# A change to a kernel

A Trainium2 kernel in raw Bass. Each change is traced through the code before it is run; then its result is given, and at the end why.

## The inputs

The reference program's inputs, by name, type and shape:

~~~text
x: float32 [6250, 128]
src: int32 [200000]
dst: int32 [200000]
L0_gnn_W1: float32 [128, 128]
L0_gnn_b1: float32 [128]
L0_gnn_W2: float32 [128, 128]
L0_gnn_b2: float32 [128]
L1_gnn_W_neigh: float32 [128, 128]
L1_gnn_b_neigh: float32 [128]
L1_gnn_W_edge: float32 [128, 256]
L1_gnn_b_edge: float32 [128]
L1_gnn_W_lin: float32 [128, 256]
L1_gnn_b_lin: float32 [128]
~~~

## The kernel

This version passes the check below. Parts that the changes do not touch are left out, as marked.

~~~python
from contextlib import ExitStack
import concourse.bass as bass
from concourse import mybir
P = 128
N_NODES, N_EDGES, D = 6250, 200000, 128
NB = -(-N_NODES // P)
LAST = N_NODES - (NB - 1) * P
G = 4
NG = -(-NB // G)
NBP = NG * G
GC = G * P
CH = 7
NCH = NB // CH
# ... lines 14 to 22 left out
def gnn(nc, x, src, dst, W1, b1, W2, b2, Wn, bn, We, be, Wl, bl, out):
    f32, bf16, i32, u8 = mybir.dt.float32, mybir.dt.bfloat16, mybir.dt.int32, mybir.dt.uint8
# ... lines 25 to 28 left out
    ds = bass.ds
    adj = nc.dram_tensor("adj", (NG, NCH, P, CH, GC), bf16, kind="Internal").ap()
    rows = nc.dram_tensor("slot_rows", (2, NB, NB, P), u8, kind="Internal").ap()
# ... lines 32 to 34 left out
    with ctx:
        def sb(name, shape, dt, c=ctx):
            return c.enter_context(nc.sbuf_tensor(name, shape, dt))
        def ps(name, shape, c):
            return c.enter_context(nc.psum_tensor(name, shape, f32))
        def sem(name):
            return ctx.enter_context(nc.semaphore(name))
        def wait(eng, s, value):
            if not isinstance(value, int) or value > 0:
                eng.wait_ge(s, value)
        xN = sb("xN", [P, NBP, D], f32)
        hT = sb("hT", [P, NBP * P], f32)
        dinvT = sb("dinvT", [P, NBP * P], f32)
        tab = sb("tab", [P, NB, 2, NB], bf16)
# ... lines 49 to 70 stand in the diff
            idS = sb("idS", [P, NT], bf16, c0)
            idD = sb("idD", [P, NT], bf16, c0)
            iotaS = sb("iotaS", [P, NB, WIN], bf16, c0)
            iotaR = sb("iotaR", [P, P, WIN], bf16, c0)
            dbase = sb("dbase", [P, NB], f32, c0)
            c1 = ExitStack()
            with c1:
# ... lines 78 to 89 left out
                s_pre, s_edge, s_w, s_x, s_b = (sem(n) for n in ("s_pre", "s_edge", "s_w", "s_x", "s_b"))
                s_const, s_dvec, s_col, s_colps, s_colout = (
                    sem(n) for n in ("s_const", "s_dvec", "s_col", "s_colps", "s_colout"))
                s_wt, s_wtout, s_win, s_w2, s_w2out = (
                    sem(n) for n in ("s_wt", "s_wtout", "s_win", "s_w2", "s_w2out"))
                s_pool = sem("s_pool")
                with nc.Block() as block:
# ... lines 97 to 113 left out
                    def _(act):
# ... lines 115 to 127 left out
                        for t, (w, scale) in enumerate(((W12, 1.0), (W22, 2.0), (ber, 1.0))):
                            nc.scalar.activation(w[:, :], pW[0][:, t * D:(t + 1) * D], ACT.Copy,
                                                 scale=scale).then_inc(s_w2out, 1)
# ... lines 131 to 157 left out
                    def _(dve):
                        nc.vector.memset(eD[:, FULL_G, :], PAD_DST).then_inc(s_pre, 1)
                        nc.vector.memset(eS[:, FULL_G, :], 0).then_inc(s_pre, 1)
                        nc.vector.memset(xN[:, NB - 1:NBP, :], 0.0).then_inc(s_pre, 1)
                        dve.wait_ge(s_const, 7)
                        nc.vector.tensor_copy(idCol[:, :], idColF[:, :]).then_inc(s_dvec, 1)
# ... lines 164 to 174 left out
                        nc.vector.scalar_tensor_tensor(out=keyR[:, :, :], in0=blkD[:, :, :], scalar=float(NB),
                                                       in1=blkS[:, :, :], op0=ALU.mult,
                                                       op1=ALU.add).then_inc(s_dvec, 1)
# ... lines 178 to 180 left out
                        nc.vector.tensor_scalar(blkS[:, :, :].bitcast(f32), eS[:, :, :], 1.0, None,
                                                ALU.add).then_inc(s_dvec, 1)
                        nc.vector.tensor_scalar(blkD[:, :, :].bitcast(f32), eD[:, :, :], 1.0, None,
                                                ALU.add).then_inc(s_dvec, 1)
# ... lines 185 to 189 left out
                        nc.vector.tensor_reduce(lessN[:, :], less[:, :, :], axis=AX.X,
                                                op=ALU.add).then_inc(s_dvec, 1)
# ... lines 192 to 196 left out
                                nc.vector.tensor_copy(t[:, g * P:g * P + k],
                                                      pT[n % 4][:, 0:k]).then_inc(s_colout, 1)
                                n += 1
# ... lines 200 to 206 stand in the diff
                    @block.tensor
                    def _(pe):
                        pe.wait_ge(s_const, 4)
                        pe.wait_ge(s_w, 5 * 16)
                        for t, k in enumerate((0, 3, 4)):
                            nc.tensor.transpose(pW[t][:, 0:D], wld[:, k, :], ident[:, :]).then_inc(s_wt, 1)
                        pe.wait_ge(s_wtout, 3)
                        pe.wait_ge(s_b, 8 * 16)
                        nc.tensor.matmul(pW[0][:, 0:D], wld[:, 1, :], Wl2T[:, :], start=True, stop=True)
                        nc.tensor.matmul(pW[0][:, D:2 * D], wld[:, 2, :], Wl2T[:, :], start=True, stop=True)
                        nc.tensor.matmul(pW[0][:, 2 * D:3 * D], bec[:, 0:1].to_broadcast([P, P]), Wl2T[:, :],
                                         start=True, stop=True).then_inc(s_w2, 1)
                        n = 0
                        for t, r in enumerate((keyR[:, :, :], blkS[:, :, :].bitcast(f32),
                                               blkD[:, :, :].bitcast(f32))):
                            pe.wait_ge(s_dvec, 10)
                            for g in range(0, EG, 4):
                                if n >= 4:
                                    pe.wait_ge(s_colout, n - 3)
                                for k in range(min(4, EG - g)):
                                    last = nc.tensor.transpose(pT[n % 4][:, k * P:(k + 1) * P], r[:, g + k, :],
                                                               ident[:, :])
                                last.then_inc(s_colps, 1)
# ... lines 230 to 391 left out
                        def leave(b, p):
                            act.wait_ge(q_bkt, b + 1)
                            nc.scalar.activation(cntB[:, ds(b, 1), :], pB[:, 0:NB].unsqueeze(1),
                                                 ACT.Copy).then_inc(q_bktout, 1)
                            act.wait_ge(q_slot, b + 1)
                            nc.scalar.activation(tab[:, ds(b, 1)].rearrange("p o v s -> p (o v s)"),
                                                 pS[p][:, 0:2 * NB], ACT.Copy).then_inc(q_tab, 1)
# ... lines 399 to 415 left out
                        def save(b, p):
                            sp.wait_ge(q_rowout, b + 1)
                            for v in range(2):
                                sp.dma_start(rows[v][:, ds(b, 1), :].rearrange("s o r -> s (o r)"),
                                             rowS[p][v * NB:(v + 1) * NB, :]).then_inc(q_rowdma[p], 16)
# ... lines 421 to 442 left out
                            def add(g, p):
                                dve.wait_ge(n_ht, g + 1)
                                nc.vector.tensor_tensor(
                                    xN[:, ds(g * G, G), :], xN[:, ds(g * G, G), :],
                                    pH[p][:, :].rearrange("p (k d) -> p k d", d=D), ALU.add).then_inc(n_add, 1)
# ... lines 448 to 506 left out
                        def turn(g, p):
                            pe.wait_ge(n_xn, g + 1)
                            wait(pe, n_out, g - 1 + (NG if add_hT else 0))
                            for k in range(G):
                                last = nc.tensor.transpose(pN[p][:, k * P:(k + 1) * P], xn[p][:, k, :],
                                                           ident[:, :])
                            last.then_inc(n_tr, 1)
# ... lines 514 to 535 left out
                        def leave(g, p):
                            act.wait_ge(n_tr, g + 1)
                            nc.scalar.activation(hT[:, ds(g * GC, GC)], pN[p][:, :], ACT.Relu).then_inc(n_out, 1)
# ... lines 539 to 550 left out
            pD = ps("pD", [P, GC], ca)
# ... lines 552 to 564 left out
                    def hot(g, c, p, nj):
                        n = g * NCH + c
                        wait(dve, a_mm, (n - 1) * CH)
                        for j in range(nj):
                            for v in range(2):
                                last = nc.vector.tensor_tensor(
                                    ohe[p][:, j, v], iotaN[:, :, :],
                                    tab[:, ds(g * G + j, 1), v, c * CH:(c + 1) * CH].to_broadcast([P, P, CH]),
                                    ALU.is_equal)
                        last.then_inc(a_oh, 1)
                        if c == 2 and not (isinstance(g, int) and g == 0):
                            degrees(g - 1)
# ... lines 577 to 652 left out
                    def leave(g, c, p, nj):
                        n = g * NCH + c
                        wait(act, a_dma[p], (n - p) * 8)
                        wait(act, a_deg, n - 1)
                        for i in range(CH):
                            act.wait_ge(a_mm, n * CH + i + 1)
                            nc.scalar.activation(blk[p][:, i, 0:nj * P], pA[i][:, 0:nj * P], ACT.Copy,
                                                 accum_out=cntP[:, ds(g, 1), c * CH + i]).then_inc(a_ev, 1)
# ... lines 661 to 674 left out
                    def save(g, c, p, nj):
                        n = g * NCH + c
                        sp.wait_ge(a_ev, (n + 1) * CH)
                        sp.dma_start(adj[ds(g, 1), c, :, :, 0:nj * P].rearrange("o p i n -> (o p) i n"),
                                     blk[p][:, :, 0:nj * P]).then_inc(a_dma[p], 16)
# ... lines 680 to 700 left out
                def each(eng, body):
                    body(0, 0)
                    body(1, 1)
                    with eng.Fori(1, NG // 2) as i:
                        body(i * 2, 0)
                        body(i * 2 + 1, 1)
                    body(NG - 1, 0)
# ... lines 708 to 756 left out
        def gcn_block(name, bias):
            cg = ExitStack()
            with cg:
                ring = sb(name + "_ring", [P, NCH, CH, GC], bf16, cg)
                sc = [sb(f"{name}_sc{i}", [P, GC], f32, cg) for i in range(2)]
                pO = [ps(f"{name}_p{i}", [P, GC], cg) for i in range(2)]
# ... lines 763 to 766 left out
                def each(eng, body):
                    body(0, 0, G)
                    body(1, 1, G)
                    with eng.Fori(1, NG // 2) as i:
                        body(i * 2, 0, G)
                        body(i * 2 + 1, 1, G)
                    body(NG - 1, 0, 1)
                with nc.Block() as block:
# ... lines 775 to 786 left out
                    def _(pe):
                        flag = pe.value_load(ctl[0:1, FLAG:FLAG + 1], min_val=0, max_val=1)
                        def own(g, p, nj, start):
                            for k in range(nj):
                                for part in range(3):
                                    last = nc.tensor.matmul(
                                        pO[p][:, k * P:(k + 1) * P],
                                        gp[:, ds(g * G + k, 1), part, :].rearrange("p o d -> p (o d)"),
                                        identb[:, :], start=start and part == 0, stop=part == 2,
                                        skip_group_check=True)
                            return last
                        def add(g, p, nj):
                            wait(pe, g_sc, g - 1)
                            for c in range(NCH):
                                pe.wait_ge(g_in[c], g * 16 + 16)
                                for i in range(CH):
                                    for part in range(3):
                                        last = nc.tensor.matmul(
# ... lines 805 to 817 left out
                    def _(dve):
                        flag = dve.value_load(ctl[0:1, FLAG:FLAG + 1], min_val=0, max_val=1)
                        def scale(g, p, nj):
                            dve.wait_ge(g_mm, g + 1)
                            wait(dve, g_out, g - 1)
                            nc.vector.tensor_tensor(sc[p][:, 0:nj * P], pO[p][:, 0:nj * P],
                                                    dinvT[:, ds(g * GC, nj * P)], ALU.mult).then_inc(g_sc, 1)
# ... lines 825 to 847 left out
                    def _(act):
                        flag = act.value_load(ctl[0:1, FLAG:FLAG + 1], min_val=0, max_val=1)
                        def leave(g, p, nj):
                            act.wait_ge(g_sc, g + 1)
                            nc.scalar.activation(hT[:, ds(g * GC, nj * P)], sc[p][:, 0:nj * P], ACT.Relu,
                                                 bias=bias[:, 0:1]).then_inc(g_out, 1)
                        with act.If(flag > 0):
                            each(act, leave)
        table_block("t1", W1s)
        gcn_block("g1", b1c)
# ... lines 858 to 878 stand in the diff
                    @block.scalar
                    def _(act):
                        def copy(g, p):
                            wait(act, h_mm, g - 1)
                            nc.scalar.activation(hs[p][:, :], hT[:, ds(g * GC, GC)], ACT.Copy).then_inc(h_hs, 1)
                        def bias(g, p):
                            act.wait_ge(h_mm, g + 1)
                            wait(act, h_y, g - 1)
# ... lines 887 to 896 stand in the diff
                        def two(g):
                            copy(g + 1, 0)
                            bias(g, 1)
# ... lines 900 to 902 left out
                        with act.Fori(1, (NG - 3) // 2) as i:
# ... lines 904 to 907 left out
                    @block.tensor
                    def _(pe):
# ... lines 910 to 930 stand in the diff
                        through(0, 0)
                        def two(g):
# ... lines 933 to 937 left out
                        with pe.Fori(1, (NG - 3) // 2) as i:
                            two(i * 2 + 1)
                        mul(NG - 1, 0)
                        through(NG - 2, 1)
# ... lines 942 to 980 stand in the diff
                            leave(i * 2, 0)
                            leave(i * 2 + 1, 1)
                        leave(NG - 1, 0)
            posT = dinvT
# ... lines 985 to 1017 stand in the diff
                            load(0)
                            with sp.Fori(1, NB) as a:
                                load(a)
# ... lines 1021 to 1088 stand in the diff
                            nc.vector.tensor_copy(hT[:, :], sumT[:, :])
# ... lines 1090 to 1171 stand in the diff
            pO = [ps(f"f_p{i}", [P, GC], ch) for i in range(2)]
            f_in, f_mm, f_cb, f_u2, f_u3, f_dma0, f_dma1 = (
                sem("f_" + n) for n in ("in", "mm", "cb", "u2", "u3", "dma0", "dma1"))
            f_dma = (f_dma0, f_dma1)
            def each(eng, body):
                body(0, 0)
                body(1, 1)
                with eng.Fori(1, NB // 2) as i:
                    body(i * 2, 0)
                    body(i * 2 + 1, 1)
                body(NB - 1, 0)
            with nc.Block() as block:
                @block.scalar
                def _(act):
                    def load(b, p):
                        wait(act, f_mm, b - 1)
                        for k, t in enumerate((posT, hT)):
                            last = nc.scalar.activation(hb[p][:, k, :], t[:, ds(b * P, P)], ACT.Copy)
                        last.then_inc(f_in, 1)
                    each(act, load)
                @block.tensor
                def _(pe):
                    def mul(b, p):
# ... lines 1195 to 1201 stand in the diff
                def _(dve):
                    def leave(b, p):
                        dve.wait_ge(f_mm, b + 1)
                        wait(dve, f_u3, b - 1)
                        nc.vector.scalar_tensor_tensor(out=u2[p][:, :], in0=ber[:, :], scalar=cntN[:, ds(b, 1)],
                                                       in1=pO[p][:, 0:D], op0=ALU.mult,
                                                       op1=ALU.add).then_inc(f_u2, 1)
                        dve.wait_ge(f_u2, b + 1)
                        wait(dve, f_dma[p], (b - p) * 8)
                        nc.vector.scalar_tensor_tensor(out=u3[p][:, :], in0=u2[p][:, :], scalar=rcnt[:, ds(b, 1)],
                                                       in1=xN[:, ds(b, 1), :].rearrange("p o d -> p (o d)"),
                                                       op0=ALU.mult, op1=ALU.add).then_inc(f_u3, 1)
                    each(dve, leave)
                @block.sync
                def _(sp):
                    def save(b, p, n=P):
                        sp.wait_ge(f_u3, b + 1)
                        sp.dma_start(out[ds(b * P, n), :], u3[p][0:n, :]).then_inc(f_dma[p], 16)
# ... lines 1220 to 1241 left out
~~~

## The check

Each version is built for the chip and then run in the instruction-level simulator with its race detector on. The run must end, and the outputs must be finite and agree with the reference within bounds. A version can fail by a data race, a semaphore race, a deadlock, NaN or inf, wrong values, a read of memory that it has not written, or a refusal by the build. The simulator fills memory that was never written with NaN and refuses most reads of bytes that still belong to an earlier tile.

## Change 1, to the kernel above

~~~diff
--- before.py
+++ after.py
@@ -49,22 +49,22 @@
         cntN = sb("cntN", [P, NB], f32)
         ident = sb("ident", [P, P], f32)
         identb = sb("identb", [P, P], bf16)
-        onesb = sb("onesb", [P, P], bf16)
         onesf = sb("onesf", [P, P], f32)
         iotaN = sb("iotaN", [P, P, CH], bf16)
-        tri = sb("tri", [P, P], bf16)
         idCol = sb("idCol", [P, 1], f32)
         idColF = sb("idColF", [P, 1], i32)
-        W1s, W2s = sb("W1s", [P, D], f32), sb("W2s", [P, D], f32)
-        WnT, Wl1T, Wl2T = (sb(n, [P, D], f32) for n in ("WnT", "Wl1T", "Wl2T"))
-        W12, W22 = sb("W12", [P, D], f32), sb("W22", [P, D], f32)
+        WnT, Wl1T = (sb(n, [P, D], f32) for n in ("WnT", "Wl1T"))
+        Wout = sb("Wout", [P, 4, D], f32)
+        Wl2T, W12, W22, WD = (Wout[:, i, :] for i in range(4))
         b1c, b2c, bec, bnc = (sb(n, [P, 1], f32) for n in ("b1c", "b2c", "bec", "bnc"))
         bnr, blr, ber = (sb(n, [P, D], f32) for n in ("bnr", "blr", "ber"))
         epsC = sb("epsC", [P, 1], f32)
         ctl = sb("ctl", [1, 64], i32)
         FLAG = 60
-        cgp = ExitStack()
-        gp = sb("gp", [P, NBP, 3, D], bf16, cgp)
+        W1s, W2s = sb("W1s", [P, D], f32), sb("W2s", [P, D], f32)
+        onesb = sb("onesb", [P, P], bf16)
+        tri = sb("tri", [P, P], bf16)
+        gp = sb("gp", [P, NBP, 3, D], bf16)
         c0 = ExitStack()
         with c0:
             keyC = sb("keyC", [P, NT], f32, c0)
@@ -200,7 +200,7 @@
                         dve.wait_ge(s_win, 1)
                         nc.vector.tensor_copy(ctl[0:1, 0:NB], pW[1][0:1, 0:NB]).then_inc(s_dvec, 1)
                         dve.wait_ge(s_w2out, 2)
-                        nc.vector.scalar_tensor_tensor(out=W12[:, :], in0=W22[:, :], scalar=-0.5, in1=W12[:, :],
+                        nc.vector.scalar_tensor_tensor(out=WD[:, :], in0=W22[:, :], scalar=-0.5, in1=W12[:, :],
                                                        op0=ALU.mult, op1=ALU.add).then_inc(s_dvec, 1)
                         dve.wait_ge(s_dvec, 14)
                         dve.wait_ge(s_colout, n)
@@ -858,21 +858,21 @@
         table_block("t2", W2s)
         gcn_block("g2", b2c)
         norm_block("n2", True)
-        cgp.close()
         ch = ExitStack()
         with ch:
-            hp = sb("hp", [P, NBP, 2, D], f32r, ch)
             cnt1 = sb("cnt1", [P, NBP], f32, ch)
+            has = sb("has", [P, NBP], f32, ch)
             rcnt = sb("rcnt", [P, NBP], f32, ch)
             ci = ExitStack()
             with ci:
                 hs, hv, hw, zt = ([sb(f"h_{n}{i}", [P, GC], f32, ci) for i in range(2)]
                                   for n in ("hs", "hv", "hw", "zt"))
-                pG, pF, pZ, pY = ([ps(f"h_{n}{i}", [P, GC], ci) for i in range(2)]
-                                  for n in ("pg", "pf", "pz", "py"))
-                (h_c, h_hs, h_mm, h_y, h_v, h_hi, h_lo, h_t, h_t2, h_z, h_zz, h_w, h_ww) = (
-                    sem("h_" + n) for n in ("c", "hs", "mm", "y", "v", "hi", "lo", "t", "t2", "z", "zz", "w",
-                                            "ww"))
+                pF = [ps(f"h_pf{i}", [P, GC], ci) for i in range(2)]
+                pG, pZ = ps("h_pg", [P, GC], ci), ps("h_pz", [P, GC], ci)
+                pY = [ps(f"h_py{i}", [P, G, 2, D], ci) for i in range(2)]
+                (h_c, h_hs, h_mm, h_y, h_v, h_hi, h_rem, h_mid, h_lo, h_t, h_t2, h_z, h_zz, h_w) = (
+                    sem("h_" + n) for n in ("c", "hs", "mm", "y", "v", "hi", "rem", "mid", "lo", "t", "t2", "z",
+                                            "zz", "w"))
                 def four(t):
                     return t.rearrange("p (k d) -> p k d", d=D)
                 with nc.Block() as block:
@@ -887,10 +887,13 @@
                             nc.scalar.activation(hw[p][:, :], pF[p][:, :], ACT.Identity,
                                                  bias=bnc[:, 0:1]).then_inc(h_t, 1)
                             act.wait_ge(h_v, g + 1)
-                            nc.scalar.activation(hp[:, ds(g * G, G), 0, :], four(hv[p][:, :]),
+                            nc.scalar.activation(gp[:, ds(g * G, G), 0, :], four(hv[p][:, :]),
                                                  ACT.Copy).then_inc(h_hi, 1)
                             act.wait_ge(h_t, g + 1)
                             nc.scalar.activation(hT[:, ds(g * GC, GC)], hw[p][:, :], ACT.Copy).then_inc(h_t2, 1)
+                            act.wait_ge(h_rem, g + 1)
+                            nc.scalar.activation(gp[:, ds(g * G, G), 1, :], four(hv[p][:, :]),
+                                                 ACT.Copy).then_inc(h_mid, 1)
                         copy(0, 0)
                         copy(1, 1)
                         bias(0, 0)
@@ -910,21 +913,21 @@
                         def mul(g, p):
                             pe.wait_ge(h_hs, g + 1)
                             wait(pe, h_t, g - 1)
-                            wait(pe, h_v, g - 1)
-                            wait(pe, h_z, g - 1)
+                            wait(pe, h_v, g)
+                            wait(pe, h_z, g)
                             nc.tensor.matmul(pF[p][:, :], WnT[:, :], hs[p][:, :], start=True, stop=True)
                             for k in range(G):
                                 for o, W in ((pG, WnT), (pZ, Wl1T)):
-                                    last = nc.tensor.matmul(o[p][:, k * D:(k + 1) * D],
+                                    last = nc.tensor.matmul(o[:, k * D:(k + 1) * D],
                                                             hs[p][:, k * P:(k + 1) * P], W[:, :],
                                                             start=True, stop=True)
                             last.then_inc(h_mm, 1)
                         def through(g, p):
                             pe.wait_ge(h_t, g + 1)
-                            wait(pe, h_w, g - 1)
+                            wait(pe, h_w, 2 * g - 2)
                             for k in range(G):
-                                last = nc.tensor.matmul(pY[p][:, k * D:(k + 1) * D], hw[p][:, k * P:(k + 1) * P],
-                                                        Wl2T[:, :], start=True, stop=True)
+                                last = nc.tensor.matmul(pY[p][:, k, :, :], hw[p][:, k * P:(k + 1) * P],
+                                                        Wout[:, 0:2, :], start=True, stop=True)
                             last.then_inc(h_y, 1)
                         mul(0, 0)
                         mul(1, 1)
@@ -942,39 +945,48 @@
                         through(NG - 1, 0)
                     @block.vector
                     def _(dve):
-                        nc.vector.memset(cnt1[:, :], 1.0).then_inc(h_c, 1)
+                        nc.vector.memset(cnt1[:, :], 0.0).then_inc(h_c, 1)
                         dve.wait_ge(h_c, 1)
-                        nc.vector.tensor_scalar(cnt1[:, 0:NB], cntN[:, :], 1.0, None, ALU.max).then_inc(h_c, 1)
+                        nc.vector.tensor_copy(cnt1[:, 0:NB], cntN[:, :]).then_inc(h_c, 1)
                         dve.wait_ge(h_c, 2)
+                        nc.vector.tensor_scalar(has[:, :], cnt1[:, :], 1.0, None, ALU.min).then_inc(h_c, 1)
+                        dve.wait_ge(h_c, 3)
+                        nc.vector.tensor_scalar(cnt1[:, :], cnt1[:, :], 1.0, None, ALU.max).then_inc(h_c, 1)
+                        dve.wait_ge(h_c, 4)
                         nc.vector.reciprocal(rcnt[:, :], cnt1[:, :]).then_inc(h_c, 1)
-                        dve.wait_ge(h_c, 3)
+                        dve.wait_ge(h_c, 5)
+                        def add(g, p):
+                            nc.vector.tensor_tensor(xN[:, ds(g * G, G), :], xN[:, ds(g * G, G), :],
+                                                    four(zt[p][:, :]), ALU.add).then_inc(h_zz, 1)
                         def leave(g, p):
                             dve.wait_ge(h_mm, g + 1)
-                            wait(dve, h_hi, g - 1)
+                            wait(dve, h_mid, g - 1)
                             wait(dve, h_lo, g - 1)
-                            nc.vector.tensor_tensor(four(hv[p][:, :]), four(pG[p][:, :]),
+                            nc.vector.tensor_tensor(four(hv[p][:, :]), four(pG[:, :]),
                                                     bnr[:, :].unsqueeze(1).to_broadcast([P, G, D]),
                                                     ALU.add).then_inc(h_v, 1)
-                            wait(dve, h_zz, g - 1)
-                            nc.vector.tensor_tensor(four(zt[p][:, :]), four(pZ[p][:, :]),
+                            wait(dve, h_zz, 3 * g - 3)
+                            nc.vector.tensor_tensor(four(zt[p][:, :]), four(pZ[:, :]),
                                                     blr[:, :].unsqueeze(1).to_broadcast([P, G, D]),
                                                     ALU.add).then_inc(h_z, 1)
                             dve.wait_ge(h_z, g + 1)
-                            wait(dve, h_ww, g - 1)
-                            nc.vector.tensor_tensor(xN[:, ds(g * G, G), :], xN[:, ds(g * G, G), :],
-                                                    four(zt[p][:, :]), ALU.add).then_inc(h_zz, 1)
+                            add(g, p)
                             dve.wait_ge(h_hi, g + 1)
-                            nc.vector.tensor_tensor(hp[:, ds(g * G, G), 1, :], four(hv[p][:, :]),
-                                                    hp[:, ds(g * G, G), 0, :].bitcast(f32),
-                                                    ALU.subtract).then_inc(h_lo, 1)
+                            dve.wait_ge(h_v, g + 1)
+                            nc.vector.tensor_tensor(four(hv[p][:, :]), four(hv[p][:, :]),
+                                                    gp[:, ds(g * G, G), 0, :], ALU.subtract).then_inc(h_rem, 1)
                             dve.wait_ge(h_y, g + 1)
-                            dve.wait_ge(h_zz, g + 1)
-                            nc.vector.tensor_tensor(four(zt[p][:, :]), four(pY[p][:, :]),
-                                                    rcnt[:, ds(g * G, G)].unsqueeze(2).to_broadcast([P, G, D]),
-                                                    ALU.mult).then_inc(h_w, 1)
-                            dve.wait_ge(h_w, g + 1)
-                            nc.vector.tensor_tensor(xN[:, ds(g * G, G), :], xN[:, ds(g * G, G), :],
-                                                    four(zt[p][:, :]), ALU.add).then_inc(h_ww, 1)
+                            for k, f in enumerate((rcnt, has)):
+                                dve.wait_ge(h_zz, 3 * g + k + 1)
+                                nc.vector.tensor_tensor(four(zt[p][:, :]), pY[p][:, :, k, :],
+                                                        f[:, ds(g * G, G)].unsqueeze(2).to_broadcast([P, G, D]),
+                                                        ALU.mult).then_inc(h_w, 1)
+                                dve.wait_ge(h_w, 2 * g + k + 1)
+                                add(g, p)
+                            dve.wait_ge(h_mid, g + 1)
+                            dve.wait_ge(h_rem, g + 1)
+                            nc.vector.tensor_tensor(gp[:, ds(g * G, G), 2, :], four(hv[p][:, :]),
+                                                    gp[:, ds(g * G, G), 1, :], ALU.subtract).then_inc(h_lo, 1)
                         leave(0, 0)
                         leave(1, 1)
                         with dve.Fori(1, NG // 2) as i:
@@ -985,33 +997,38 @@
             cr = ExitStack()
             with cr:
                 COLS = CH * P
-                NU = 2 * NCH
-                UN = (4, 3)
                 sumT = sb("sumT", [P, NBP * P], f32, cr)
-                idr = [sumT[:, :].bitcast(u8)[:, c * 2 * COLS:(c + 1) * 2 * COLS].rearrange(
-                    "p (v n) -> p v n", v=2) for c in range(NCH)]
-                pick = [sb(f"pick{i}", [P, 2, G * P], f32r, cr) for i in range(2)]
-                put = [sb(f"put{i}", [P, P, G], f32r, cr) for i in range(2)]
-                msg = [sb(f"msg{i}", [P, G, 2, 2, D], f32r, cr) for i in range(2)]
-                agg = sb("agg", [P, 2, D], f32, cr)
-                half = sb("half", [P, NB], f32, cr)
-                pE = [ps(f"pE{i}", [P, G, P], cr) for i in range(2)]
-                pH = [ps(f"pH{i}", [P, G, 2, P], cr) for i in range(2)]
+                idr = [sumT[:, :].bitcast(u8)[:, c * 2 * COLS:(c + 1) * 2 * COLS] for c in range(NCH)]
+                agg0 = NCH * 2 * COLS // 4
+                agg = sumT[:, agg0:agg0 + 2 * D].rearrange("p (v d) -> p v d", v=2)
+                dif = sb("dif", [P, 1], f32, cr)
+                pick = [sb(f"pick{i}", [P, 2 * COLS], bf16, cr) for i in range(2)]
+                put = [sb(f"put{i}", [P, P, CH], f32r, cr) for i in range(2)]
+                msg = [sb(f"msg{i}", [P, CH, 2, 2, D], f32r, cr) for i in range(2)]
+                nega = [sb(f"nega{i}", [P, 3, D], bf16, cr) for i in range(2)]
+                pD = [ps(f"pD{i}", [P, 2 * G, P], cr) for i in range(2)]
                 pAg = ps("pAg", [P, 2, D], cr)
                 pTr = ps("pTr", [P, 2, P], cr)
                 e_in = [sem(f"e_in{c}") for c in range(NCH)]
-                (e_pick, e_put, e_gath, e_pos, e_low, e_b, e_sum, e_agg, e_tr, e_out, e_own, e_half) = (
-                    sem("e_" + n) for n in ("pick", "put", "gath", "pos", "low", "b", "sum", "agg", "tr", "out",
-                                            "own", "half"))
+                e_pick, e_put, e_neg, e_gath, e_hi, e_low, e_sum, e_agg, e_tr, e_out = (
+                    sem("e_" + n) for n in ("pick", "put", "neg", "gath", "hi", "low", "sum", "agg", "tr", "out"))
+                def each(eng, body):
+                    body(0, 0, True, False)
+                    body(1, 1, False, False)
+                    with eng.Fori(1, NB // 2) as i:
+                        body(i * 2, 0, False, False)
+                        body(i * 2 + 1, 1, False, False)
+                    body(NB - 1, 0, False, True)
                 with nc.Block() as block:
                     @block.sync
                     def _(sp):
                         flag = sp.value_load(ctl[0:1, FLAG:FLAG + 1], min_val=0, max_val=1)
                         def load(a):
                             for c in range(NCH):
-                                wait(sp, e_pick, (a - 1) * NU + 2 * c + 2)
+                                wait(sp, e_pick, (a - 1) * NCH + c + 1)
                                 for v in range(2):
-                                    sp.dma_start(idr[c][:, v, :], rows[v][ds(a, 1), c * CH:(c + 1) * CH, :]
+                                    sp.dma_start(idr[c][:, v * COLS:(v + 1) * COLS],
+                                                 rows[v][ds(a, 1), c * CH:(c + 1) * CH, :]
                                                  .rearrange("o b r -> (o b r)").partition_broadcast(P)
                                                  ).then_inc(e_in[c], 16)
                         with sp.If(flag > 0):
@@ -1021,68 +1038,55 @@
                     @block.vector
                     def _(dve):
                         flag = dve.value_load(ctl[0:1, FLAG:FLAG + 1], min_val=0, max_val=1)
-                        def hot(a, u):
-                            c, n, p = u // 2, UN[u % 2], u % 2
-                            if u % 2 == 0:
-                                dve.wait_ge(e_in[c], a * 32 + 32)
-                            wait(dve, e_gath, a * NU + u - 1)
-                            o = (u % 2) * UN[0] * P
-                            nc.vector.tensor_scalar(pick[p][:, 0, 0:n * P], idr[c][:, 0, o:o + n * P],
-                                                    idCol[:, 0:1], -1.0, ALU.is_equal, ALU.mult)
-                            nc.vector.tensor_scalar(pick[p][:, 1, 0:n * P], idr[c][:, 1, o:o + n * P],
-                                                    idCol[:, 0:1], None, ALU.is_equal).then_inc(e_pick, 1)
-                            wait(dve, e_sum, a * NU + u - 1)
-                            b0 = c * CH + (u % 2) * UN[0]
+                        def one_hot_nodes(a, c, q):
+                            p = (q + c) % 2
+                            dve.wait_ge(e_in[c], a * 32 + 32)
+                            wait(dve, e_gath, a * NCH + c - 1)
+                            nc.vector.tensor_scalar(pick[p][:, :], idr[c], idCol[:, 0:1], None,
+                                                    ALU.is_equal).then_inc(e_pick, 1)
+                        def one_hot_slots(a, c, q):
+                            p = (q + c) % 2
+                            wait(dve, e_sum, a * NCH + c - 1)
                             nc.vector.tensor_tensor(
-                                put[p][:, :, 0:n], iotaN[:, :, 0:n],
-                                tab[:, b0:b0 + n, 0, ds(a, 1)].rearrange("p b o -> p (b o)").unsqueeze(1)
-                                .to_broadcast([P, P, n]), ALU.is_equal).then_inc(e_put, 1)
-                        def low(a, u):
-                            n, p = UN[u % 2], u % 2
-                            dve.wait_ge(e_pos, a * NU + u + 1)
-                            nc.vector.scalar_tensor_tensor(
-                                out=msg[p][:, 0:n, 1, 0, :], in0=pE[p][:, 0:n, :], scalar=0.0,
-                                in1=msg[p][:, 0:n, 0, 0, :].bitcast(f32), op0=ALU.max,
-                                op1=ALU.subtract).then_inc(e_low, 1)
-                        def own(a):
-                            dve.wait_ge(e_agg, a + 1)
-                            for t in range(2):
-                                wait(dve, e_own, a * 2 + t)
+                                put[p][:, :, :], iotaN[:, :, :],
+                                tab[:, c * CH:(c + 1) * CH, 0, ds(a, 1)].rearrange("p b o -> p (b o)")
+                                .unsqueeze(1).to_broadcast([P, P, CH]), ALU.is_equal).then_inc(e_put, 1)
+                        def low(a, c, q):
+                            p = (q + c) % 2
+                            for v, floor in ((1, -3e38), (0, 0.0)):
+                                dve.wait_ge(e_hi, (a * NCH + c) * 2 + 2 - v)
                                 nc.vector.scalar_tensor_tensor(
-                                    out=agg[:, 0, :], in0=hp[:, ds(a, 1), t, :].rearrange("p o d -> p (o d)")
-                                    .bitcast(f32), scalar=half[:, ds(a, 1)], in1=agg[:, 0, :],
-                                    op0=ALU.mult, op1=ALU.add).then_inc(e_own, 1)
-                        def block_of(a):
-                            hot(a, 0)
-                            for u in range(NU):
-                                if u + 1 < NU:
-                                    hot(a, u + 1)
-                                if u == 0 and not isinstance(a, int):
-                                    own(a - 1)
-                                low(a, u)
-                        nc.vector.tensor_scalar(half[:, :], cntN[:, :], 0.5, None, ALU.mult).then_inc(e_half, 1)
-                        dve.wait_ge(e_half, 1)
+                                    out=msg[p][:, :, 1, v, :], in0=pD[p][:, 0:CH, :], scalar=floor,
+                                    in1=msg[p][:, :, 0, v, :].bitcast(f32), op0=ALU.max,
+                                    op1=ALU.subtract).then_inc(e_low, 1)
+                        def block_of(a, q, first, last):
+                            def ahead(make, c):
+                                if c < NCH:
+                                    make(a, c, q)
+                                elif not last:
+                                    make(a + 1, c - NCH, 1 - q)
+                            if first:
+                                one_hot_nodes(0, 0, 0)
+                                one_hot_nodes(0, 1, 0)
+                                one_hot_slots(0, 0, 0)
+                            for c in range(NCH):
+                                low(a, c, q)
+                                ahead(one_hot_nodes, c + 2)
+                                ahead(one_hot_slots, c + 1)
                         with dve.If(flag > 0):
-                            block_of(0)
-                            with dve.Fori(1, NB) as a:
-                                block_of(a)
-                            own(NB - 1)
+                            each(dve, block_of)
                         with dve.Else():
                             nc.vector.memset(posT[:, :], 0.0)
                             nc.vector.memset(sumT[:, :], 0.0)
                             dve.drain()
-                            d1 = agg[:, 0, 0:1]
                             with dve.Fori(0, N_EDGES) as e:
                                 s = dve.value_load(src1[0:1, ds(e, 1)], min_val=0, max_val=N_NODES - 1)
                                 d = dve.value_load(dst1[0:1, ds(e, 1)], min_val=0, max_val=N_NODES - 1)
-                                nc.vector.tensor_tensor(d1, hT[:, ds(d, 1)], hT[:, ds(s, 1)], ALU.subtract)
-                                nc.vector.scalar_tensor_tensor(out=posT[:, ds(s, 1)], in0=hT[:, ds(s, 1)],
-                                                               scalar=0.5, in1=posT[:, ds(s, 1)],
-                                                               op0=ALU.mult, op1=ALU.add)
-                                nc.vector.tensor_tensor(sumT[:, ds(s, 1)], sumT[:, ds(s, 1)], hT[:, ds(d, 1)],
-                                                        ALU.add)
+                                nc.vector.tensor_tensor(dif[:, :], hT[:, ds(d, 1)], hT[:, ds(s, 1)],
+                                                        ALU.subtract)
                                 dve.drain()
-                                nc.vector.scalar_tensor_tensor(out=posT[:, ds(s, 1)], in0=d1, scalar=0.0,
+                                nc.vector.tensor_tensor(sumT[:, ds(s, 1)], sumT[:, ds(s, 1)], dif[:, :], ALU.add)
+                                nc.vector.scalar_tensor_tensor(out=posT[:, ds(s, 1)], in0=dif[:, :], scalar=0.0,
                                                                in1=posT[:, ds(s, 1)], op0=ALU.max,
                                                                op1=ALU.add)
                                 dve.drain()
@@ -1090,82 +1094,95 @@
                     @block.tensor
                     def _(pe):
                         flag = pe.value_load(ctl[0:1, FLAG:FLAG + 1], min_val=0, max_val=1)
-                        def gather(a, u):
-                            c, n, p = u // 2, UN[u % 2], u % 2
-                            pe.wait_ge(e_pick, a * NU + u + 1)
-                            wait(pe, e_low, a * NU + u - 1)
-                            wait(pe, e_b, a * NU + u - 1)
-                            b0 = c * CH + (u % 2) * UN[0]
-                            for k in range(n):
-                                minus_a, b = (pick[p][:, v, k * P:(k + 1) * P] for v in range(2))
-                                for t in range(2):
-                                    nc.tensor.matmul(pE[p][:, k, :], minus_a, hp[:, ds(a, 1), t, :].rearrange(
-                                        "p o d -> p (o d)"), start=t == 0, stop=False)
-                                for t in range(2):
-                                    nc.tensor.matmul(pE[p][:, k, :], b, hp[:, b0 + k, t, :],
-                                                     start=False, stop=t == 1)
-                                last = nc.tensor.matmul(pH[p][:, k, :, :], b, hp[:, b0 + k, :, :],
-                                                        start=True, stop=True)
+                        def gather(a, c, q):
+                            p = (q + c) % 2
+                            pe.wait_ge(e_pick, a * NCH + c + 1)
+                            wait(pe, e_low, (a * NCH + c - 1) * 2)
+                            if c == 0:
+                                pe.wait_ge(e_neg, a + 1)
+                            for k in range(CH):
+                                for t in range(3):
+                                    nc.tensor.matmul(pD[p][:, k, :], pick[p][:, k * P:(k + 1) * P],
+                                                     nega[q][:, t, :], start=t == 0, stop=False)
+                                for t in range(3):
+                                    last = nc.tensor.matmul(pD[p][:, k, :],
+                                                            pick[p][:, COLS + k * P:COLS + (k + 1) * P],
+                                                            gp[:, c * CH + k, t, :], start=False, stop=t == 2)
                             last.then_inc(e_gath, 1)
-                        def total(a, u):
-                            n, p = UN[u % 2], u % 2
-                            pe.wait_ge(e_put, a * NU + u + 1)
-                            pe.wait_ge(e_b, a * NU + u + 1)
-                            pe.wait_ge(e_low, a * NU + u + 1)
-                            if u == 0:
+                        def total(a, c, q):
+                            p = (q + c) % 2
+                            pe.wait_ge(e_put, a * NCH + c + 1)
+                            pe.wait_ge(e_hi, (a * NCH + c + 1) * 2)
+                            pe.wait_ge(e_low, (a * NCH + c + 1) * 2)
+                            if c == 0:
                                 wait(pe, e_agg, a)
-                            for k in range(n):
+                            for k in range(CH):
                                 for t in range(2):
                                     last = nc.tensor.matmul(
                                         pAg[:, :, :], put[p][:, :, k], msg[p][:, k, t, :, :],
-                                        start=u == 0 and k == 0 and t == 0,
-                                        stop=u == NU - 1 and k == n - 1 and t == 1)
+                                        start=c == 0 and k == 0 and t == 0,
+                                        stop=c == NCH - 1 and k == CH - 1 and t == 1)
                             last.then_inc(e_sum, 1)
                         def turn(a):
                             pe.wait_ge(e_agg, a + 1)
-                            pe.wait_ge(e_own, 2 * a + 2)
-                            wait(pe, e_out, a)
+                            wait(pe, e_out, a * 2)
                             for v in range(2):
                                 last = nc.tensor.transpose(pTr[:, v, :], agg[:, v, :], ident[:, :])
                             last.then_inc(e_tr, 1)
-                        def block_of(a):
-                            gather(a, 0)
-                            for u in range(NU):
-                                if u + 1 < NU:
-                                    gather(a, u + 1)
-                                total(a, u)
-                                if u == 0 and not isinstance(a, int):
+                        def block_of(a, q, first, last):
+                            if first:
+                                gather(0, 0, 0)
+                            for c in range(NCH):
+                                if c + 1 < NCH:
+                                    gather(a, c + 1, q)
+                                elif not last:
+                                    gather(a + 1, 0, 1 - q)
+                                total(a, c, q)
+                                if c == 1 and not first:
                                     turn(a - 1)
+                            if last:
+                                turn(a)
                         with pe.If(flag > 0):
-                            block_of(0)
-                            with pe.Fori(1, NB) as a:
-                                block_of(a)
-                            turn(NB - 1)
+                            each(pe, block_of)
                     @block.scalar
                     def _(act):
                         flag = act.value_load(ctl[0:1, FLAG:FLAG + 1], min_val=0, max_val=1)
+                        def negate(a, q):
+                            wait(act, e_sum, (a - 1) * NCH)
+                            nc.scalar.activation(nega[q][:, :, :], gp[:, ds(a, 1), :, :].rearrange(
+                                "p o t d -> p (o t) d"), ACT.Copy, scale=-1.0).then_inc(e_neg, 1)
+                        def first_parts(a, c, q):
+                            p = (q + c) % 2
+                            act.wait_ge(e_gath, a * NCH + c + 1)
+                            wait(act, e_sum, a * NCH + c - 1)
+                            nc.scalar.activation(msg[p][:, :, 0, 1, :], pD[p][:, 0:CH, :],
+                                                 ACT.Copy).then_inc(e_hi, 1)
+                            nc.scalar.activation(msg[p][:, :, 0, 0, :], pD[p][:, 0:CH, :],
+                                                 ACT.Relu).then_inc(e_hi, 1)
+                        def sums(a):
+                            act.wait_ge(e_sum, (a + 1) * NCH)
+                            wait(act, e_tr, a)
+                            nc.scalar.activation(agg[:, :, :], pAg[:, :, :], ACT.Copy).then_inc(e_agg, 1)
                         def save(a):
                             act.wait_ge(e_tr, a + 1)
-                            nc.scalar.activation(posT[:, ds(a * P, P)], pTr[:, 0, :], ACT.Copy)
+                            nc.scalar.activation(posT[:, ds(a * P, P)], pTr[:, 0, :], ACT.Copy).then_inc(e_out, 1)
                             nc.scalar.activation(hT[:, ds(a * P, P)], pTr[:, 1, :], ACT.Copy).then_inc(e_out, 1)
-                        def leave(a):
-                            for u in range(NU):
-                                if u == 2 and not isinstance(a, int):
+                        def block_of(a, q, first, last):
+                            if first:
+                                negate(0, 0)
+                            for c in range(NCH):
+                                first_parts(a, c, q)
+                                if c == 0 and not first:
+                                    sums(a - 1)
+                                if c == 2 and not first:
                                     save(a - 1)
-                                n, p = UN[u % 2], u % 2
-                                act.wait_ge(e_gath, a * NU + u + 1)
-                                wait(act, e_sum, a * NU + u - 1)
-                                nc.scalar.activation(msg[p][:, 0:n, 0, 0, :], pE[p][:, 0:n, :],
-                                                     ACT.Relu).then_inc(e_pos, 1)
-                                nc.scalar.activation(msg[p][:, 0:n, :, 1, :], pH[p][:, 0:n, :, :],
-                                                     ACT.Copy).then_inc(e_b, 1)
-                            act.wait_ge(e_sum, (a + 1) * NU)
-                            nc.scalar.activation(agg[:, :, :], pAg[:, :, :], ACT.Copy).then_inc(e_agg, 1)
+                                if c == 3 and not last:
+                                    negate(a + 1, 1 - q)
+                            if last:
+                                sums(a)
+                                save(a)
                         with act.If(flag > 0):
-                            leave(0)
-                            with act.Fori(1, NB) as a:
-                                leave(a)
-                            save(NB - 1)
+                            each(act, block_of)
             hb = [sb(f"f_hb{i}", [P, 2, P], f32, ch) for i in range(2)]
             u2, u3 = ([sb(f"f_{n}{i}", [P, D], f32, ch) for i in range(2)] for n in ("v", "w"))
             cb = [sb(f"f_cb{i}", [P, D], f32, ch) for i in range(2)]
@@ -1195,7 +1212,7 @@
                         pe.wait_ge(f_in, b + 1)
                         wait(pe, f_u2, b - 1)
                         nc.tensor.matmul(pO[p][:, 0:D], hb[p][:, 0, :], W22[:, :], start=True, stop=False)
-                        nc.tensor.matmul(pO[p][:, 0:D], hb[p][:, 1, :], W12[:, :], start=False,
+                        nc.tensor.matmul(pO[p][:, 0:D], hb[p][:, 1, :], WD[:, :], start=False,
                                          stop=True).then_inc(f_mm, 1)
                     each(pe, mul)
                 @block.vector
~~~

### Trace

**Step 1. Hunks.**
- Allocation: `Wout` packs `Wl2T, W12, W22, WD`; `W1s`, `W2s`, `onesb`, `tri` move; `gp` stays alive.
- Setup DVE: writes `WD` instead of updating `W12` in place.
- h phase, allocation: `hp` goes, `has` comes; `pG`, `pZ` become single; `pY` doubles; `h_rem`, `h_mid` are new and `h_ww` goes.
- h phase, ACT, PE and DVE: three bf16 parts go to `gp`; `through` uses 256 columns; `leave` does three adds.
- e phase: units of 7, `pD` of two banks, `nega`, `agg` inside `sumT`, split `e_hi`, lookahead by `each`.
- f phase: the second matmul reads `WD`.

**Step 2. Is the algebra kept?** The old result was W22(R + c·h/2) + WD·B, where R sums relu(hb-ha) and B sums hb. With S = B - c·h this equals W22·R + WD·S + c·h·W12. After division by max(c,1) the last term is min(c,1)·h·W12. The new `has` is min(c,1), and `pY[p][:, :, 1, :]` is h·W12 because `Wout[:, 0:2, :]` holds `Wl2T, W12`. `W12` must stay unmodified, and `out=WD[:, :]` leaves it so. The Else branch sums `dif` and its relu, so it matches.

**Step 3. SBUF in the e phase.** Persistent bytes per partition:
- `xN`, `hT`, `dinvT`: 79872. `tab`: 9604. `cntN`: 196.
- `ident`, `identb`, `onesf`, `onesb`, `tri`: 1792. `iotaN`: 1792.
- `W1s`, `W2s`: 1024. `WnT`, `Wl1T`: 1024. `Wout`: 2048. Rows: 1536.
- Small columns 28, `ctl` 256. Sum 99172.

`gp` is 52·3·128·2 = 39936, giving 139108. `cnt1`, `has`, `rcnt` add 624: 139732. The `cr` scope adds `sumT` 26624, `dif` 4, `pick` 7168, `put` 7168, `msg` 28672 and `nega` 1536, together 71172. The total is 210904. The Trainium skill, "SBUF — State Buffer", gives about 208 KiB usable, which is 212992. The margin is about 2,000 bytes, and rounding every tensor to 32 bytes costs about 330. It fits. The c0 peak grows by 512 bytes and cannot be formed, since `NT` and `WIN` are left out.

**Step 4. PSUM space.** In the h phase `pF` has 2 banks, `pG` and `pZ` one each, and `pY` 4 (4·2·128·4 = 4096 bytes each): exactly 8. Each `through` output is 1024 bytes, within one bank. In the e phase `pD` has 4 banks, plus `pAg` and `pTr`. `pD` slots k=0..3 are in its first bank and 4..6 in its second; each k finishes six matmuls before the next k starts, so a later start cannot break an open sum.

**Step 5. Do the h semaphores hang?** `mul(0)` and then `leave(0)` give h_v=1, h_z=1, so `mul(1)` passes `wait(pe, h_v, g)`. `bias(0)` gives h_t=1 and h_hi=1; `through(0)` passes with bound -2. DVE subtracts: h_rem=1; ACT then writes mid: h_mid=1. In `leave(0)` h_zz goes 1, then h_w=1, h_zz=2, h_w=2, h_zz=3, and h_mid is met. At g=2 the bounds are h_mid>=1, h_lo>=1, h_zz>=3 and h_w>=2, each exactly the finished group 0. At g=12 `through` asks h_w>=22, groups 0..10. `two` is partly left out; the printed ending `mul(NG - 1, 0)` before `through(NG - 2, 1)` fits this order.

**Step 6. In-place `hv`.** ACT reads `hv` for hi, and DVE subtracts after `h_hi >= g + 1`. ACT reads it for mid after `h_rem`, and the low part follows `h_mid` and `h_rem`. Reuse at g+2 is held by `h_mid` and `h_lo`. Ordered.

**Step 7. e loop by hand.** Let n = 7a+c; since q = a mod 2, p equals n mod 2. The pairs cover a = 0, 1, 2..47, 48.
- n=0: DVE picks 0 and 1 and makes put 0; ACT gives e_neg=1; PE gathers 0, then 1 with low bound 0; ACT gives e_hi=2; DVE gives e_low=2; `total(0)` runs.
- n=2: gather needs e_pick 3 and e_low 2; pick 2 needs e_gath 1; `first_parts` needs e_sum 1. All came earlier.
- a=1, c=0: `sums(0)` waits for e_sum 7, and PE's `total(0,6)` precedes `gather(1,1)`. `total(1,0)` waits for e_agg 1. `turn(0)` follows `total(1,1)`; `save(0)` at c=2 waits for e_tr 1.
- a=48: no lookahead; `turn(48)` meets `sums` and `save`.

`negate(a+1)` waits for e_sum 7a, so the earlier reader of that `nega` slot has finished. No cycle is seen.

**Step 8. `sumT` overlap.** The seven `idr` slices take 7·1792 = 12544 bytes, so `agg0` is 3136 and `agg` uses words 3136..3391 of 6656. They are disjoint. Reloads wait for the e_pick of the same c, and each `e_in[c]` wait asks for the full 32.

**Step 9. Who reads `pD` together?** ACT issues `msg[p][:, :, 0, 1, :], pD[p][:, 0:CH, :]` with one `e_hi`, then Relu on the same `pD[p][:, 0:CH, :]` with the second. DVE's `low` starts with v=1 and waits for `(a * NCH + c) * 2 + 2 - v`. At n=0 that is 1, so it is released when ACT's first copy completes.

Does anything hold DVE until the Relu is done? The second count, 2, is awaited only for v=0. The Relu waits for no `e_low`. So the Relu's read of `pD[0]` and DVE's first read of `pD[0]` are unordered, over both banks and all 128 partitions. This repeats at n=1 on `pD[1]`, in the middle, and at n=342.

Is a read beside a read harmless? The Trainium skill, "PSUM — Partial Sum Buffer", says that ScalarE and VectorE on one bank and quadrant collide, reads against reads included, and that the chip does not arbitrate. Writes to `msg` stay disjoint (part 0, v=0 against part 1, v=1), so the PSUM bank is the only conflict.

**Step 10. Other bank users.** `gather(n)` waits for e_low 2(n-1), whose v=0 part waited for both e_hi, so PE stays away from both readers. In the h phase ACT reads `pF` while DVE reads `pG`, `pZ` and `pY`: separate banks. Packing of `pAg` and `pTr` is not shown; nothing rests on it.

**Step 11. Weighing.** Space, counts, slot reuse and algebra hold. What remains is the pair in step 9, which no wait orders. Whether the detector counts two reads of a bank is the doubt; the stated hardware rule does. The forecast is a PSUM bank conflict between ACT's Relu and DVE's first `low`.

Verdict before the run: it fails with a data race (chance of passing: 42 in 100).

### Result

The version failed with a data race.

~~~text
PsumBankConflict: PSUM bank conflict (core 0): DVE READ(pD0) and the earlier Activation READ(pD0) both use PSUM bank 0, partitions 0-31, and nothing orders them: the earlier instruction is Activation instruction #1003 and engine DVE is only synchronized with Activation instructions through #1002.
Prior Instruction I-13666 : ACT Activation out=[dt.float32r@msg0_set:[[3584, 128], [512, 7], [1, 128]]] in=[dt.float32@pD0_set:[[1024, 128], [1, 896]], 0, 1, 0] func=ActivationFunctionType.Relu  update:S[e_hi]++1
Current Instruction I-10792 : DVE TensorScalarPtr wait:S[e_hi]>=1 out=[dt.float32r@msg0_set+384:[[3584, 128], [512, 7], [1, 128]]] in=[dt.float32@pD0_set:[[1024, 128], [1, 896]], -300000000000000000000000000000000000000, dt.float32@msg0_set+128:[[3584, 128], [512, 7], [1, 128]]] op0=AluOpType.max reverse0=False op1=AluOpType.subtract reverse1=False apply_transpose=False is_tensor_scalar_addr=False is_scalar_tensor_tensor=True is_tensor_tensor_scan=False negate_second_output=False  update:S[e_low]++1
~~~

## Trying a fix

Step 9 found this fault: Activation #1003 is the Relu read of pD0, and #1002, whose e_hi>=1 releases DVE's v=1 read, is the Copy before it. Both reads use PSUM bank 0. The repair makes both DVE reads await both e_hi increments.

~~~diff
--- before.py
+++ after.py
@@ -1055,5 +1055,5 @@
                             p = (q + c) % 2
                             for v, floor in ((1, -3e38), (0, 0.0)):
-                                dve.wait_ge(e_hi, (a * NCH + c) * 2 + 2 - v)
+                                dve.wait_ge(e_hi, (a * NCH + c) * 2 + 2)
                                 nc.vector.scalar_tensor_tensor(
                                     out=msg[p][:, :, 1, v, :], in0=pD[p][:, 0:CH, :], scalar=floor,
~~~

At unit n both DVE reads now wait for e_hi 2n+2, so ACT's Copy and Relu have finished with pD. Neither ACT instruction waits for this unit's e_low, so no cycle arises; counts and space stay as they were. Later reuse is held by gather's e_low wait. The remaining risk is a later fault in the e or f phase, in a left-out line or in the output bounds, that the first stop hid. Chance of passing: 85 in 100.

The patched version passed the check.

The run confirms that making both `low` reads await both `e_hi` increments cures the conflict in the simulator; it shows nothing of a chip, since the patched version was not run on one. DVE gives up overlapping its v=1 read with the Relu, which was the conflict itself. The wait before v=0 now repeats a count already met. The change otherwise stays whole, and no other printed line needs the same mending.

## Why change 1 failed

Two engines on one PSUM bank and partition group need an order, for reads too; the checker's message applies that rule. In the passing kernel ACT's only read of `pE` was the Relu, and `low` waited for its `e_pos`; ACT's Copy read `pH`, another tensor.

The hazard is real on trn2: the Trainium skill's PSUM page measured such reads raising `PSUM_COLLISION` and mostly returning wrong data. This kernel on a chip: not run.

The trace in hindsight. Step 9 decided it. The result settles step 11's doubt, since the checker does count read against read. Recounted and found right: 210904 bytes with about 2,000 spare, 8 banks in the h phase, `agg0` 3136, the last n of 342, and the h_zz and h_w bounds. Step 10 is false where it says of the packing of `pAg` and `pTr` that nothing rests on it: `save(a - 1)` reads `pTr` on ACT while PE may go on writing `pAg` in `total(a, 2, q)`, with no wait between them, so a shared bank would conflict there too. The kernel before the change has the same two tensors and a like overlap and passes, as does the patched version. Step 5 rested partly on left-out lines of `two`, step 3's rounding of about 330 bytes is an estimate, and the c0 peak could not be formed. That the patched version keeps those allocations and counts and passes supports steps 3, 5 and 7 in the simulator.

To carry over. When a change lets ScalarE and VectorE both read one PSUM bank and quadrant, check that every read of the one is ordered, before or after, with every read of the other, since two unordered reads there by different engines already conflict.
